# A change to a kernel

A Trainium2 kernel in raw Bass. Each change is traced through the code before it is run; then its result is given, and at the end why.

## The inputs

From the reference program:

~~~python
kernel_name = 'mk_gnn_preln_d1_gnn_r8_e717e5'
_drawn_inputs = setup_inputs
def setup_inputs(seed: int=0):
    np.random.seed(seed)
    _w = jnp.asarray
    def _rec_inputs():
        import jax
        import jax.numpy as jnp
        _gk = jax.random.key(seed)
        x = -0.0003713 + 1 * jax.random.normal(jax.random.fold_in(_gk, 1), (6250, 128), jnp.float32)
        _s = jax.random.randint(jax.random.fold_in(_gk, 2), (100000,), 0, 6250, jnp.int32)
        _d = jax.random.randint(jax.random.fold_in(_gk, 3), (100000,), 0, 6250, jnp.int32)
        _loop = jnp.arange(6250, dtype=jnp.int32)
        src = jnp.concatenate([_s, _d, _loop])
        dst = jnp.concatenate([_d, _s, _loop])
        _o = jnp.argsort(dst, stable=True)
        src = src[_o]
        dst = dst[_o]
        edge_attr_64 = 0.000155561 + 1.00019 * jax.random.normal(jax.random.fold_in(_gk, 11), (206250, 64), jnp.float32)
        return (x, src, dst, edge_attr_64)
    x, src, dst, edge_attr_64 = _rec_inputs()
    def _L0_gnn_setup():
        import jax, jax.numpy as jnp
        import numpy as np
        N, E, D, ED = (12500, 75000, 128, 64)
        RMS_EPS = 1.1920929e-07
        DEG_POWER = 0.5
        key = jax.random.key(seed)
        ks = jax.random.split(key, 12)
        s = 0.05
        return {'x': jax.random.normal(ks[0], (N, D), jnp.float32), 'edge_index': jax.random.randint(ks[1], (2, E), 0, N, jnp.int32), 'edge_attr': jax.random.normal(ks[2], (E, ED), jnp.float32), 'W1n': jax.random.normal(ks[3], (D, D), jnp.float32) * s, 'b1n': jnp.zeros((D,), jnp.float32), 'W2n': jax.random.normal(ks[4], (D, D), jnp.float32) * s, 'b2n': jnp.zeros((D,), jnp.float32), 'W1e': jax.random.normal(ks[5], (ED, D), jnp.float32) * s, 'b1e': jnp.zeros((D,), jnp.float32), 'W2e': jax.random.normal(ks[6], (D, D), jnp.float32) * s, 'b2e': jnp.zeros((D,), jnp.float32), 'gin_eps': jnp.float32(0.0), 'rms_w': jnp.ones((D,), jnp.float32)}
    _L0_gnn_all = _L0_gnn_setup()
    _L0_gnn_in = {k: v for k, v in _L0_gnn_all.items() if k in ('W1n', 'b1n', 'W2n', 'b2n', 'W1e', 'b1e', 'W2e', 'b2e', 'gin_eps', 'rms_w')}
    del _L0_gnn_all
    return {'x': x, 'src': src, 'dst': dst, 'edge_attr_64': edge_attr_64, 'L0_gnn_W1n': _L0_gnn_in['W1n'], 'L0_gnn_b1n': _L0_gnn_in['b1n'], 'L0_gnn_W2n': _L0_gnn_in['W2n'], 'L0_gnn_b2n': _L0_gnn_in['b2n'], 'L0_gnn_W1e': _L0_gnn_in['W1e'], 'L0_gnn_b1e': _L0_gnn_in['b1e'], 'L0_gnn_W2e': _L0_gnn_in['W2e'], 'L0_gnn_b2e': _L0_gnn_in['b2e'], 'L0_gnn_gin_eps': _L0_gnn_in['gin_eps'], 'L0_gnn_rms_w': _L0_gnn_in['rms_w']}
def setup_inputs(seed=0):
    import zlib
    import numpy as np
    out = dict(_drawn_inputs(seed))
    spreads = {'L0_gnn_b1n': (0.0, 1.396),
     'L0_gnn_b2n': (0.0, 0.606),
     'L0_gnn_b1e': (0.0, 2.0),
     'L0_gnn_b2e': (0.0, 2.0),
     'L0_gnn_rms_w': (1.0, 0.2)}
    factors = {'edge_attr_64': 8.0, 'L0_gnn_W1e': 8.0, 'L0_gnn_W2e': 3.995}
    for name, (base, spread) in spreads.items():
        noise = np.random.default_rng([zlib.crc32(name.encode()), seed]).standard_normal(out[name].shape)
        drawn = base * np.exp(spread * noise) if base else spread * noise
        out[name] = jnp.asarray(drawn.astype(out[name].dtype))
    for name, factor in factors.items():
        out[name] = (out[name] * factor).astype(out[name].dtype)
    return out
~~~

## The kernel

This version passes the check below. Parts that the changes do not touch are left out, as marked.

~~~python
import concourse.bass as bass
from concourse import mybir
from contextlib import ExitStack
F32 = mybir.dt.float32
F16 = mybir.dt.float16
BF16 = mybir.dt.bfloat16
I32 = mybir.dt.int32
I16 = mybir.dt.int16
ALU = mybir.AluOpType
ACT = mybir.ActivationFunctionType
AX = mybir.AxisListType
N, E, D, ED = 6250, 206250, 128, 64
NB = 128
NBLK = -(-N // NB)
# ... lines 15 to 35 stand in the diff
LOW_RUNS = [-(-256 * (LOOKS[p + 1] - LOOKS[p]) // (2 * LOW_ROWS)) * 2 for p in range(NPH)]
# ... lines 37 to 64 stand in the diff
XW = ROW + D
SLICE = 7
DVE_SLICES = 2
J = 2 * S
assert J * DT == S * TS and DC <= 128
DIV, SHIFT = 2675, 17
assert all(n * DIV >> SHIFT == n // NBLK and n * DIV < 2 ** 24 for n in range(NB * NBLK))
ACCW = N + 2 * WIN
ROWP = -(-S * LOW_STEP // 128)
MASKED = -4096.0
# ... lines 75 to 80 stand in the diff
    ctx = ExitStack()
    with ctx:
        def sb(name, shape, dt=F32):
            return ctx.enter_context(nc.sbuf_tensor(name, shape, dt))
        def sem(name, scope=ctx):
            return scope.enter_context(nc.semaphore(name))
        table = nc.dram_tensor("node_rows", (NP, ROW), F32).ap()
        s_kp = nc.dram_tensor("s_kp", (1, NBLK, NB), F32).ap()
        low_src = nc.dram_tensor("low_src", (128, ROWP), F16).ap()
        acc = sb("acc", [128, ACCW])
        t_words = sb("t_words", [128, NBLK * D])
        rel_s = sb("rel_s", [128, S, TS], I16)
        rel_d = sb("rel_d", [128, S, TD])
        lo_h = sb("lo_h", [128, S, TD], F16)
        iota_l = sb("iota_l", [128, 128, LB], F16)
        hi_f = sb("hi_f", [128, S, TD])
        code = sb("code", [128, S, TD])
        s_parts = sb("s_parts", [128, LK], F16)
        off = sb("off", [128, 3, S])
        base_f = sb("base_f", [1, 2 * S])
        base_i = sb("base_i", [1, 2 * S], I32)
        npass_i = sb("npass_i", [1, 2], I32)
# ... lines 103 to 108 stand in the diff
        w1n = sb("w1n", [D, D])
        w2n = sb("w2n", [D, D])
# ... lines 111 to 114 left out
        eps1 = sb("eps1", [128, 1])
        bias_split = sb("bias_split", [128, 2, 4 * D], BF16)
# ... lines 117 to 123 stand in the diff
        iota_h = sb("iota_h", [128, NBLK])
        idx = sb("idx", [128, S, TG], I32)
        part_f = sb("part_f", [128, 1])
        win_pos = sb("win_pos", [128, 2])
        ones = sb("ones", [128, 128])
        stat = sb("stat", [128, 6, NBLK])
# ... lines 130 to 135 left out
        extreme = sb("extreme", [128, 8])
        outside = sb("outside", [128, 8], BF16)
        arena = sb("arena", [128, 30100])
        bank2 = [ctx.enter_context(nc.psum_tensor(f"bank{2 * i}_{2 * i + 1}", [128, 1024], F32)) for i in range(4)]
        bank = [bank2[i // 2][:, i % 2 * 512:i % 2 * 512 + 512] for i in range(8)]
        T16 = t_words[:, :].bitcast(F16).rearrange("p (k f) -> p k f", k=NBLK)
# ... lines 142 to 180 left out
        halves = [(0, 4 * SLICE), (4 * SLICE, NBLK)]
        def per_node(ap, p0=0, p1=128):
# ... lines 183 to 191 stand in the diff
        loop.idx = idx
        loop.edge_rows = take(2, TG, XW).rearrange("p (u t w) -> p u t w", u=2, t=TG)
        attr_words = take(2 * TS // 2 * 128)
        loop.attr = attr_words.rearrange("p (u q e) -> p u q e", u=2, q=TS // 2)
        loop.early_s = attr_words[:, 0:EARLY * NB].rearrange("p (k n) -> p k n", n=NB)
        loop.early_rows = attr_words[:, EARLY * NB:EARLY * (NB + ROW)].rearrange("p (k d) -> p k d", d=ROW)
        epilogue_from = o[0]
        loop.r_d = take(TD, D).rearrange("p (t d) -> p t d", t=TD)
        strip_words = take(2 * NBLK * XC // 2)
        loop.strip = strip_words.bitcast(F16).rearrange("p (u k c) -> p u k c", u=2, k=NBLK)
        loop.scratch = strip_words[:, 0:S * TD].rearrange("p (s t) -> p s t", s=S)
        loop.low_b = take(2 * LOW_STEP // 2).bitcast(F16).rearrange("p (u e) -> p u e", u=2)
        loop.low_t = take(RL * LOW_OUT // 2).bitcast(F16).rearrange("p (r e) -> p r e", r=RL)
        loop.code_oh = take(PB * 2 * NBLK * WS // 2).bitcast(F16).rearrange("p (u t k w) -> p u t k w", u=PB, t=2, w=WS)
        loop.low_oh = take(2 * LB * 128 // 2).bitcast(F16).rearrange("p (u n t) -> p u n t", u=2, t=LB)
        loop.match_d = take(GW * TD // 2).bitcast(F16).rearrange("p (w t) -> p w t", t=TD)
        loop.match_g = take(GW * TG // 2).bitcast(F16).rearrange("p (w t) -> p w t", t=TG)
        loop.sel_d = take(TD, GW).rearrange("p (t w) -> p t w", t=TD)
        loop.sel_g = take(TG, GW).rearrange("p (t w) -> p t w", t=TG)
        loop.s_d = take(2, TD).rearrange("p (u t) -> p u t", u=2)
        loop.place = take(3, WIN).rearrange("p (a n) -> p a n", a=3)
        loop.sum_g = take(2 * D)
        loop.sum_d = take(D)
        loop.sum_x = take(D)
        loop.turned = take(2 * WIN)
        loop.picked = take(4 * NBLK)
# ... lines 218 to 225 left out
        def begin_sync(sp):
            sp.dma_start(dst_e.bitcast(I32), t["dst_e"]).then_inc(dst_in, 16)
            sp.dma_start(heads.bitcast(I32), t["heads"].broadcast_to((128, S * TS))).then_inc(heads_in, 16)
            sp.dma_start(head_off.bitcast(I32), t["head_off"]).then_inc(edge_in, 16)
            sp.dma_start(base_b.bitcast(I32), t["base"].broadcast_to((128, 2 * S))).then_inc(edge_in, 16)
# ... lines 231 to 266 left out
        def begin_scalar(act):
# ... lines 268 to 271 left out
            for j, (k0, k1) in enumerate(slices):
                if k0 >= halves[1][0]:
                    act.wait_ge(x_in[j], 16)
                    for k in range(k0, k1):
                        ins = nc.scalar.activation(rows[:, k, 1:ROW], x_sb[:, k, :], ACT.Copy, accum_out=stat[:, 0, k:k + 1])
            ins.then_inc(summed_x, 1)
            act.wait_ge(mean_ready, 1)
            for k in range(*halves[1]):
                ins = nc.scalar.activation(rows[:, k, 1:ROW], x_sb[:, k, :], ACT.Square, bias=stat[:, 1, k:k + 1],
                                           accum_out=stat[:, 2, k:k + 1])
            ins.then_inc(summed_sq, 1)
# ... lines 283 to 287 left out
            for j, (k0, k1) in enumerate(slices):
                for k in range(k0, k1):
                    ins = nc.scalar.activation(rows[:, k, 1:ROW], x_sb[:, k, :], ACT.Relu, bias=stat[:, 4, k:k + 1],
                                               scale=stat[:, 3, k:k + 1])
                ins.then_inc(normed, 1)
# ... lines 293 to 297 left out
            nc.scalar.activation(s_rows[0:NBLK, :], bank[3][0:NBLK, 0:NB], ACT.Copy).then_inc(s_kept, 1)
            act.wait_ge(scale_s, 1)
            for k in range(slices[DVE_SLICES][0], NBLK):
                nc.scalar.activation(scaled_rows[:, k, :], rows[:, k, 1:ROW], ACT.Copy, scale=stat[:, 0, k:k + 1]).then_inc(scaled_late, 1)
            for j, (k0, k1) in enumerate(slices):
# ... lines 303 to 307 left out
                if k1 * D > 2 * S * TS:
                    act.wait_ge(low_src_out, 16)
                nc.scalar.activation(T16[:, k0:k1, 0:D], scaled_rows[:, k0:k1, :], ACT.Copy).then_inc(high_part, 1)
        def begin_gpsimd(pool):
            def numbers(out, pattern, channel=0):
                nc.gpsimd.iota(out, pattern=pattern, base=0, channel_multiplier=channel,
# ... lines 314 to 320 stand in the diff
            numbers(iota_h[:, :], [[1, NBLK]])
            numbers(iota_c[:, :], [[1, CW]])
            numbers(iota_l[:, :, :], [[1, 128], [0, LB]])
            left = E - 1 - 128 * (TILES - 1)
            for out, ready in ((steps_of(rel, TS), rel_ready), (rel_s, rel_s_ready)):
                pool.wait_ge(ready, 1)
                nc.gpsimd.memset(out[:, S - SHORT:S, TS - 1:TS], MASKED).then_inc(masked, 1)
# ... lines 328 to 330 left out
                if ready is rel_ready:
                    pool.wait_ge(based, 1)
                    nc.gpsimd.memset(acc[:, :], 0.0).then_inc(acc_clear, 1)
# ... lines 334 to 336 left out
            pool.wait_ge(scaled_late, 2 * SLICE)
            pool.wait_ge(stored, 16)
# ... lines 339 to 347 stand in the diff
                pe.wait_ge(oh_ready, p + 1)
                for j in range(J):
                    mm = nc.tensor.matmul(bank[5][0:DC, j:j + 1], tile_oh[:, j, :, :].rearrange("p w t -> p (w t)"), ones_bf[:, 0:1],
                                          start=True, stop=True)
                mm.then_inc(counted, 1)
                pe.wait_ge(spread_ready, p + 1)
                for j in range(J):
                    mm = nc.tensor.matmul(bank[7][:, 0:NBLK], low_of[0:DC, :, j], high_of[0:DC, :, j], start=False, stop=j == J - 1,
                                          skip_group_check=True)
                mm.then_inc(placed, 1)
            pe.wait_ge(zeros_ready, 1)
            nc.tensor.matmul(bank[7][:, 0:NBLK], zeros_bf[:, :], zeros_bf[:, 0:NBLK], start=True, stop=True).then_inc(placed, 1)
# ... lines 360 to 364 left out
            nc.tensor.transpose(bank[3][0:NBLK, 0:NB], stat[:, 1, :], ident[:, :]).then_inc(s_turned, 1)
            pe.wait_ge(split_in, 16 * 12)
            pe.wait_ge(dve_done, 1)
        def begin_vector(v):
            n, n_roots = [0], [0]
            def step(ins):
                n[0] += 1
                ins.then_inc(dve, 1)
                v.wait_ge(dve, n[0])
            nc.vector.memset(ones_bf[:, :], 1.0)
            nc.vector.memset(outside[:, :], 0.0)
# ... lines 376 to 384 stand in the diff
            nc.vector.tensor_copy(tile_pos[:, :], pos_i[:, 1:2])
            nc.vector.tensor_copy(win_pos[:, 1:2], pos_i[:, 2:3])
            step(nc.vector.tensor_copy(stat[:, 5, 4:5], pos_i[:, 0:1]))
            nc.vector.scalar_tensor_tensor(out=win_pos[:, 0:1], in0=stat[:, 5, 4:5], scalar=-float(W), in1=part_f[:, :],
                                           op0=ALU.mult, op1=ALU.add)
# ... lines 390 to 402 left out
            nc.vector.tensor_tensor(off[:, 0:2, :], off_v[:, 0:2, :], base_v[:, 0:1, :].broadcast_to((128, 2, S)), ALU.subtract)
            step(nc.vector.tensor_tensor(off[:, 2, :], off_v[:, 2, :], base_v[:, 1, :], ALU.subtract))
            flat_o = off[:, :, :].rearrange("p a s -> p (a s)")
# ... lines 406 to 416 stand in the diff
                    ins = nc.vector.bn_stats(bn[:, k, :], x_sb[:, k, :])
                step(ins)
# ... lines 419 to 451 left out
            def offsets():
                inverse_root(stat[:, 3, :], stat[:, 2, :], stat[:, 0, :])
                nc.vector.tensor_tensor(stat[:, 4, :], stat[:, 1, :], stat[:, 3, :], ALU.mult).then_inc(scale_ready, 1)
            def inverse_root(root, of, a):
# ... lines 456 to 460 left out
                step(nc.vector.tensor_scalar(a, a, -0.5, 1.5, ALU.mult, ALU.add))
# ... lines 462 to 464 left out
            late = slice(*halves[1])
            v.wait_ge(summed_x, 1)
# ... lines 467 to 473 stand in the diff
            nc.vector.scalar_tensor_tensor(out=rel, in0=heads, scalar=penalty[:, 0:1], in1=rel, op0=ALU.mult,
                                           op1=ALU.add).then_inc(rel_ready, 1)
            nc.vector.tensor_scalar(nid_f[:, :], head_off[:, 3 * S:5 * S], fast[:, 0:1], tile_pos[:, 0:1], ALU.mult, ALU.add)
            v.wait_ge(masked, MASKS // 2)
            nc.vector.tensor_scalar(rel_d[:, :, :], steps_of(rel, TS)[:, :, 0:TD], MID, None, ALU.add).then_inc(npass_ready, 1)
            def degree_pass(p):
                m = [0]
                def pass_step(ins):
                    m[0] += 1
                    ins.then_inc(deg_step, 1)
# ... lines 484 to 487 left out
                for w in range(W):
                    ins = nc.vector.tensor_scalar(tile_oh[:, :, w, :], rel_t, float(w) - MID, None, ALU.is_equal)
                ins.then_inc(oh_ready, 1)
# ... lines 491 to 502 left out
                nc.vector.tensor_tensor(high_of[0:DC, :, :], high_of[0:DC, :, :],
                                        nid_h[0:DC, 2, :].unsqueeze(1).broadcast_to((DC, NBLK, J)), ALU.mult).then_inc(spread_ready, 1)
# ... lines 505 to 528 left out
            for (out, _), (a, h) in zip(by_group(rel_flat, heads), by_group(dst_e, heads)):
                ins = nc.vector.tensor_tensor(out, a, h, ALU.subtract)
# ... lines 531 to 571 left out
        begin_gpsimd(nc.gpsimd)
        begin_tensor(nc.tensor)
        begin_vector(nc.vector)
# ... lines 575 to 581 stand in the diff
             squared, ms_ready, rms_ready, inverse, normed, y_ready, stored) = split_sems(
                "h_turned weighted combined hidden_ps hidden_ready mlp_ps out_ready "
                "squared_out ms_ready rms_ready inverse normed_out y_ready stored_out", st)
            G = 4
            GROUPS = -(-NBLK // G)
            CHUNK = 2
# ... lines 588 to 603 left out
            def live(e):
                return 0 <= e < GROUPS
# ... lines 606 to 616 left out
            def _(pe):
                def turn_rows(e):
# ... lines 619 to 623 left out
                    for g in range(n):
                        mm = nc.tensor.transpose(hT_b[u][:, g, :], row(e * G + g), ident[:, :])
# ... lines 626 to 632 left out
                def mlp(e):
# ... lines 634 to 638 left out
                    for g in range(n):
                        mm = nc.tensor.matmul(mlp_b[u][:, g, :], hidT[:, u, g, :], w2n[:, :], start=False, stop=g == n - 1)
# ... lines 641 to 649 left out
            def _(act):
# ... lines 651 to 656 left out
                def square(e):
                    act.wait_ge(out_ready, e + 1)
                    for g in range(blocks(e)):
                        ins = nc.scalar.activation(squares[:, e % 2, g, :], row(e * G + g), ACT.Square,
                                                   accum_out=norm[:, 0, e % 4, g:g + 1])
                    ins.then_inc(squared, 1)
                def root(e):
                    here = norm[:, 1, e % 4, 0:blocks(e)]
# ... lines 665 to 674 left out
            def _(v):
# ... lines 676 to 681 left out
                def finish(e):
# ... lines 683 to 686 left out
                    for g in range(n):
                        out = row(e * G + g)
                        ins = nc.vector.scalar_tensor_tensor(out=out, in0=out, scalar=norm[:, 2, e % 4, g:g + 1], in1=rmsw_b[:, :],
# ... lines 690 to 732 left out
            def _(sp):
                def load(q):
                    here = slice(q * CHUNK * G, min(NBLK, (q + 1) * CHUNK * G))
                    sp.dma_start(s_b[:, here, :], s_kp[:, here, :].broadcast_to((128, here.stop - here.start, NB))).then_inc(s_in[q], 16)
                    sp.dma_start(rows_of(here.start, here.stop), per_node(table)[:, here, :]).then_inc(rows_in[q], 16)
                def load_x(q):
                    here = slice(q * CHUNK * G, min(NBLK, (q + 1) * CHUNK * G))
# ... lines 740 to 746 left out
                for e in range(GROUPS):
# ... lines 748 to 750 left out
                    if e * G < PREST:
                        p, k0, k1 = OUT_PARTS[-1][1], e * G, min(PREST, e * G + G)
                        sp.dma_start(t["out"][p * NBLK + k0:p * NBLK + k1, :].unsqueeze(0), x_sb[p:p + 1, k0:k1, :]).then_inc(stored, 16)
# ... lines 754 to 756 left out
def clear(nc, sems):
    nc.all_engine_barrier()
    engines = [nc.sync, nc.scalar, nc.vector, nc.gpsimd, nc.tensor]
    for i, s in enumerate(sems):
# ... lines 761 to 767 left out
def units(k):
    return (UNITS_D + UNITS_G)[k][1]
def pairs_of(p):
    first = sum(units(k) for k in range(PHASES[p][0])) // 2
# ... lines 772 to 777 stand in the diff
    for c in range(-1, S + 2):
        one(c, c % 2)
def encode(nc, part, code, hi_f, rel_d, inside, step):
    if part == 0:
        nc.vector.tensor_scalar(inside, rel_d[:, :, :], 0.0, None, ALU.is_ge)
        step(nc.vector.scalar_tensor_tensor(out=code[:, :, :], in0=hi_f[:, :, :], scalar=float(W), in1=rel_d[:, :, :],
                                            op0=ALU.mult, op1=ALU.add))
    if part == 1:
        step(nc.vector.scalar_tensor_tensor(out=inside, in0=rel_d[:, :, :], scalar=float(W), in1=inside, op0=ALU.is_lt, op1=ALU.mult))
    if part == 2:
        step(nc.vector.scalar_tensor_tensor(out=code[:, :, :], in0=code[:, :, :], scalar=1.0, in1=inside, op0=ALU.add, op1=ALU.mult))
    if part == 3:
        step(nc.vector.tensor_scalar(code[:, :, :], code[:, :, :], -1.0, None, ALU.add))
def column(c):
    return c if isinstance(c, int) else bass.ds(c, 1)
def load_numbers(sp, t, loop, loaded):
    sp.dma_start(loop.idx.rearrange("p s t -> p (s t)"), t["src_g"]).then_inc(loaded, 16)
def low_of_step(low_src, c):
    run = low_src.rearrange("p r -> (p r)")[c * LOW_STEP:(c + 1) * LOW_STEP]
    return run.unsqueeze(0).broadcast_to((128, LOW_STEP))
# ... lines 798 to 804 stand in the diff
    sel_d, sel_g, s_d, idx, place = loop.sel_d, loop.sel_g, loop.s_d, loop.idx, loop.place
    match_d, match_g = loop.match_d, loop.match_g
    sum_g, sum_d, sum_x, turned = loop.sum_g, loop.sum_d, loop.sum_x, loop.turned
    with ExitStack() as st:
# ... lines 809 to 814 left out
        codes_ready = known("codes_ready")
# ... lines 816 to 830 left out
        tile_ps = known("tile_ps")
        strip_ready = known("strip_ready")
        x_ps = known("x_ps")
        x_ready = known("x_ready")
# ... lines 835 to 843 left out
        pair_bank = bank2[2]
# ... lines 845 to 848 left out
        def pass_sync(sp):
            def one(c, u):
# ... lines 851 to 862 left out
                sp.dma_start(low_b[:, u, :], low_of_step(low_src, c)).then_inc(low_in[u], 16)
# ... lines 864 to 868 left out
            sp.dma_start(loop.early_s, s_kp[:, 0:EARLY, :].broadcast_to((128, EARLY, NB))).then_inc(early_in, 16)
            sp.dma_start(loop.early_rows, table.rearrange("(p k) d -> p k d", k=NBLK)[:, 0:EARLY, :]).then_inc(early_in, 16)
# ... lines 871 to 874 left out
        def pass_gpsimd(pool):
            def one(c, u):
                if not live(c):
                    return
                for i in range(UG):
                    if not (isinstance(c, int) and c < 2):
                        pool.wait_ge(summed_g, (c - 2) * UG + (i + 1))
# ... lines 882 to 891 stand in the diff
            steps(pool, one)
            for u in range(2):
# ... lines 894 to 896 left out
        def pass_tensor(pe):
            def edge_mlp(c, u, p):
# ... lines 899 to 907 left out
                for j, pair in enumerate(pairs):
                    for odd in range(2):
                        rowsof = slice(odd * ED, odd * ED + ED)
                        at = odd * 512 + j * D
                        mm = nc.tensor.matmul(z_bank[:, at:at + D], attr[rowsof, u, pair, :], w1e[rowsof, :],
                                              start=False, stop=j == len(pairs) - 1)
                mm.then_inc(z_ps, 1)
            def look(c, p):
                first, last = LOOKS[p], LOOKS[p + 1]
# ... lines 917 to 919 left out
                for k in range(first, last):
                    for j in range(2):
                        nth = 2 * (k - first) + j
                        at = nth * NBLK
                        for part in range(2):
                            mm = nc.tensor.matmul(look_ps[:, at:at + NBLK], low_t[:, (c * NPH + p) % RL, nth * 128:(nth + 1) * 128],
                                                  s_parts[:, part * NBLK:(part + 1) * NBLK], start=part == 0, stop=part == 1)
                mm.then_inc(looked, 1)
            def sum_dense(c, k):
                pe.wait_ge(sel_d_ready, c * UD + (k + 1))
                pe.wait_ge(r_ready, c * U + (k + 1))
                if k == 0 and not (isinstance(c, int) and c < 1):
                    pe.wait_ge(sum_d_ready, c)
                    pe.wait_ge(sum_g_ready, c)
# ... lines 934 to 940 stand in the diff
                pe.wait_ge(r_ready, c * U + (UD + i + 1))
                if i == 0:
                    pe.wait_ge(sum_d_ready, c + 1)
                first, n = UNITS_G[i]
                for g in range(n):
                    mm = nc.tensor.matmul(sum_g_ps[g * GW:(g + 1) * GW, :], sel_g[:, first + g, :], edge_rows[:, u, first + g, 1:XW],
                                          start=i == 0, stop=i == UG - 1, tile_position=(0, g * GW))
                mm.then_inc(summed_g, 1)
            def count_pair(c, u, p):
                pe.wait_ge(pair_ready, c * NA + (p + 1))
# ... lines 951 to 957 stand in the diff
                    pe.wait_ge(strip_ready, 2 * (c * NA + NA))
                    if not (isinstance(c, int) and c < 1):
                        pe.wait_ge(x_ready, c * 2)
                for k in range(k0, k1):
                    mm = nc.tensor.matmul(x_sum[0:XC, 0:2 * D], strip[:, u, k, :], T16[:, k, :],
                                          start=k == 0, stop=k == NBLK - 1)
                if k1 == NBLK:
                    mm.then_inc(x_ps, 1)
# ... lines 966 to 974 left out
            def window_gathered(c):
                pe.wait_ge(turned_ready, c + 1)
                nc.tensor.matmul(win_g, w2e[:, :], turned[:, WIN:2 * WIN], start=True, stop=False)
                nc.tensor.matmul(win_g, sum_g[:, 0:D], place[:, 2, :], start=False, stop=True).then_inc(win_g_ps, 1)
            def window_dense(c):
                pe.wait_ge(x_ready, c * 2 + 2)
                nc.tensor.matmul(win_d, w2e[:, :], turned[:, 0:WIN], start=True, stop=False)
                nc.tensor.matmul(win_d, sum_x[0:XC, :], place[0:XC, 0, :], start=False, stop=True).then_inc(win_d_ps, 1)
            def one(c, u):
                for p in range(NPH):
                    last = p == NPH - 1
# ... lines 986 to 988 left out
                        for i in range(UG):
                            sum_gathered(c - 1, 1 - u, i)
# ... lines 991 to 997 stand in the diff
                    if c == S and p == 0:
                        spread_rows(c - 1, 1 - u, 0, NBLK)
                    elif c < S and live(c - 1) and SPREAD_AT[p] < SPREAD_AT[p + 1]:
                        spread_rows(c - 1, 1 - u, SPREAD_AT[p], SPREAD_AT[p + 1])
# ... lines 1002 to 1011 left out
        def pass_scalar(act):
            def relu(c, u, k):
# ... lines 1014 to 1016 left out
                if k < UD:
                    first, n = UNITS_D[k]
                    if not (isinstance(c, int) and c < 1):
                        act.wait_ge(summed_d, (c - 1) * UD + (k + 1))
                    out = r_d[:, first:first + n, :]
                else:
                    first, n = UNITS_G[k - UD]
                    if not (isinstance(c, int) and c < 2):
                        act.wait_ge(summed_g, (c - 2) * UG + (k - UD + 1))
# ... lines 1026 to 1029 left out
            def keep_counts(c, u, p):
                for j in range(2):
                    act.wait_ge(tile_ps, 2 * (c * NA + p) + (j + 1))
                    if p == 0 and j == 0 and not (isinstance(c, int) and c < 2):
                        act.wait_ge(x_ps, c - 1)
                    tile = 2 * p + j
                    nc.scalar.activation(strip[:, u, :, tile * W:tile * W + W],
                                         pair_bank[:, j * 512:j * 512 + CW].rearrange("p (k w) -> p k w", w=W), ACT.Copy).then_inc(strip_ready, 1)
            def one(c, u):
# ... lines 1039 to 1045 left out
                if live(c - 1):
                    act.wait_ge(summed_d, c * UD)
# ... lines 1048 to 1050 left out
                for p in range(NPH):
# ... lines 1052 to 1056 left out
                    if live(c):
                        if p > 0:
                            keep_counts(c, u, 2 * p)
# ... lines 1060 to 1066 stand in the diff
                if p == 0 and c >= 2:
                    v.wait_ge(low_in[u], (c - u) * 8)
# ... lines 1069 to 1071 left out
                nc.vector.tensor_scalar(low_t[:, (c * NPH + p) % RL, 0:LOW_ROWS * run].rearrange("p (a r) -> p a r", a=LOW_ROWS),
                                        low_b[:, u, LOW_AT[p]:LOW_AT[p + 1]].rearrange("p (a r) -> p a r", a=LOW_ROWS)[:, :, 0:run],
                                        part_f[:, 0:1], None, ALU.is_equal).then_inc(low_t_ready, 1)
            def pair(c, u, p):
                if c * NA + p >= PB:
                    v.wait_ge(tile_ps, 2 * (c * NA + p - PB + 1))
                if 2 * p % LB == 0:
# ... lines 1079 to 1088 stand in the diff
                here = rel_s[:, column(c), first:first + n]
                return nc.vector.tensor_tensor(to, here.unsqueeze(1).broadcast_to((128, GW, n)), iota_r[:, :, 0:n], ALU.is_equal)
            def pick_s(c, u, k):
                v.wait_ge(looked, look_of(c * UL + k))
                for j in range(2):
                    at_slot, at = slice(2 * k + j, 2 * k + j + 1), (2 * (k % 2) + j) * NBLK
                    ins = nc.vector.scalar_tensor_tensor(
                        out=loop.picked[:, at:at + NBLK], in0=iota_h[:, :], scalar=hi_f[:, column(c), at_slot],
                        in1=look_ps[:, at:at + NBLK], op0=ALU.is_equal, op1=ALU.mult, accum_out=s_d[:, u, at_slot])
                ins.then_inc(s_ready, 1)
            def match_dense(c):
                match(match_d[:, :, :], c, 0, TD).then_inc(equal_d, 1)
            def scale_dense(c, u, j):
                first, n = UNITS_D[j]
                here = slice(first, first + n)
                v.wait_ge(s_ready, c * UL + UL)
                v.wait_ge(equal_d, c + 1)
                if not (isinstance(c, int) and c < 1):
                    v.wait_ge(summed_d, (c - 1) * UD + (j + 1))
                nc.vector.tensor_tensor(sel_d[:, here, :], match_d[:, :, here].rearrange("p w t -> p t w"),
                                        s_d[:, u, here].unsqueeze(2).broadcast_to((128, n, GW)), ALU.mult).then_inc(sel_d_ready, 1)
            def match_gathered(c):
                match(match_g[:, :, :], c, TD, TG).then_inc(equal_g, 1)
            def scale_gathered(c, u, i):
                first, n = UNITS_G[i]
                here = slice(first, first + n)
# ... lines 1115 to 1118 left out
                nc.vector.tensor_tensor(sel_g[:, here, :], match_g[:, :, here].rearrange("p w t -> p t w"),
                                        edge_rows[:, u, here, 0:1].broadcast_to((128, n, GW)), ALU.mult).then_inc(sel_g_ready, 1)
# ... lines 1121 to 1123 left out
            def add_windows(c):
# ... lines 1125 to 1128 left out
                nc.vector.tensor_tensor(acc[:, bass.ds(base_g, WIN)], acc[:, bass.ds(base_g, WIN)], win_g, ALU.add).then_inc(added, 1)
                v.wait_ge(added, c * 2 + 1)
                nc.vector.tensor_tensor(acc[:, bass.ds(base_d, WIN)], acc[:, bass.ds(base_d, WIN)], win_d, ALU.add).then_inc(added, 1)
            def keep_x(c):
# ... lines 1133 to 1139 stand in the diff
            def places(c):
# ... lines 1141 to 1147 stand in the diff
                n[0] += 1
                ins.then_inc(codes_ready, 1)
                v.wait_ge(codes_ready, n[0])
# ... lines 1151 to 1153 left out
            def one(c, u):
                for p in range(NPH):
                    last = p == NPH - 1
# ... lines 1157 to 1162 left out
                    if live(c + 1) and not last:
                        turn_low(c + 1, 1 - u, p + 1)
                    if live(c + 2) and last:
                        turn_low(c + 2, u, 0)
                    if live(c - 1) and p == 0:
# ... lines 1168 to 1174 stand in the diff
                    if live(c) and p == 1:
                        match_dense(c)
# ... lines 1177 to 1205 left out
def kernel(**inputs):
# ... lines 1207 to 1229 left out
    dense = src[tile_of_slot[:, :TD]]
# ... lines 1231 to 1258 left out
~~~

## The check

Each version is built for the chip and then run in the instruction-level simulator with its race detector on. The run must end, and the outputs must be finite and agree with the reference within bounds. A version can fail by a data race, a semaphore race, a deadlock, NaN or inf, wrong values, a read of memory that it has not written, or a refusal by the build. The simulator fills memory that was never written with NaN and refuses most reads of bytes that still belong to an earlier tile.

## Change 1, to the kernel above

~~~diff
--- before.py
+++ after.py
@@ -15,21 +15,21 @@
 NP = 128 * NBLK
 OUT_PARTS = [(0, 112), (112, N // NBLK)]
 PREST = N - N // NBLK * NBLK
-WIN = 128
-TD, TG = 18, 16
+WIN = 96
+TD, TG = 20, 16
 TS = TD + TG
-LOOKS = [0, 2, 4, 6, 8, 9]
-UNITS_D = [(0, 4), (4, 4), (8, 4), (12, 4), (16, 2)]
+LOOKS = [0, 2, 4, 6, 8, 10]
+UNITS_D = [(0, 4), (4, 4), (8, 4), (12, 4), (16, 4)]
 UNITS_G = [(0, 4), (4, 4), (8, 4), (12, 4)]
 UD, UG = len(UNITS_D), len(UNITS_G)
 U = UD + UG
 PHASES = [(0, 1), (2, 3), (4, 5), (6, 7), (8,)]
 NPH = len(PHASES)
-SPREAD_AT = [0, 8, 10, 24, 38, 49]
+SPREAD_AT = [0, 10, 12, 27, 42, 49]
 UL = TD // 2
 RL = 2
 PB = 3
-GROUP_AT = [0, 5, 10, 14]
+GROUP_AT = [0, 5, 10, 15]
 GROUP_G = [0, 4, 8, 12]
 TILES = -(-E // 128)
 LOW_ROWS, LOW_GAP = 3, 2
@@ -37,28 +37,28 @@
 LOW_AT = [sum(LOW_ROWS * (run + LOW_GAP) for run in LOW_RUNS[:p]) for p in range(NPH + 1)]
 LOW_STEP = LOW_AT[NPH]
 LOW_OUT = LOW_ROWS * max(LOW_RUNS)
-S = -(-TILES // (TS - 1)) - 1
+S = -(-TILES // TS)
 SHORT = S * TS - TILES
 assert 0 < SHORT <= S
 FIRST_TILE = [c * TS - max(0, c - (S - SHORT)) for c in range(S + 1)]
-SLOTS_D = [(g, i) for i in range(4) for g in range(4)] + [(0, 4), (1, 4)]
+SLOTS_D = [(g, i) for i in range(5) for g in range(4)]
 SLOTS_G = [(g, i) for i in range(4) for g in range(4)]
 TILE_D, TILE_G = [GROUP_AT[g] + i for g, i in SLOTS_D], [TD + GROUP_G[g] + i for g, i in SLOTS_G]
 assert TILE_G[-1] == TS - 1
 LAST_SLOT = (TILE_D + TILE_G).index(TS - 2)
 AP = 3
-ATTR_PAIRS = [0, 8, 15, 17]
+ATTR_PAIRS = [0, 8, 16, 18]
 ATTR_PHASES = [0, 2, 4, 5]
-W = 7
+W = 6
 DT = TS // 2
 DC = DT * W
 GW = 32
 CW = NBLK * W
-WS = W + 1
+WS = 8
 XC = TD * W
 NPASS = -(-N // W)
 NA = TD // 2
-LB = 6
+LB = 10
 LK = 2 * NBLK
 SCALE_S = 2.0 ** 15
 ROW = 1 + D
@@ -75,6 +75,7 @@
 EARLY = 16
 MID = (W - 1) / 2
 MASKS = 4
+CHECKS = 6
 EPS_LN = 1e-5
 EPS_RMS = 1.1920929e-07
 def build(nc, t):
@@ -103,6 +104,7 @@
         npass_f = sb("npass_f", [128, 1])
         fast = sb("fast", [128, 1])
         penalty = sb("penalty", [128, 1])
+        drop = sb("drop", [128, 1])
         x_scale = sb("x_scale", [128, 2])
         w1e = sb("w1e", [2 * ED, D])
         w2e = sb("w2e", [D, D])
@@ -117,7 +119,7 @@
         ones_bf = sb("ones_bf", [128, 128], BF16)
         zeros_bf = sb("zeros_bf", [1, 128], BF16)
         ident = sb("ident", [128, 128])
-        iota = sb("iota", [128, WIN])
+        iota = sb("iota", [128, 128])
         iota_s = sb("iota_s", [128, GW])
         iota_r = sb("iota_r", [128, GW, TD], F16)
         iota_c = sb("iota_c", [128, CW], F16)
@@ -183,9 +185,8 @@
             return ap[p0 * NBLK:p1 * NBLK, :].rearrange("(p k) d -> p k d", k=NBLK)
         def by_group(a, of_heads):
             a, h = steps_of(a, TS), steps_of(of_heads, TS)
-            dense, rest = a[:, :, 0:16].rearrange("p s (i g) -> p s i g", g=4), a[:, :, TD:TS].rearrange("p s (i g) -> p s i g", g=4)
-            return [(dense, h[:, :, 0:4].unsqueeze(2).broadcast_to((128, S, 4, 4))),
-                    (a[:, :, 16:TD], h[:, :, 0:2]),
+            dense, rest = a[:, :, 0:TD].rearrange("p s (i g) -> p s i g", g=4), a[:, :, TD:TS].rearrange("p s (i g) -> p s i g", g=4)
+            return [(dense, h[:, :, 0:4].unsqueeze(2).broadcast_to((128, S, 5, 4))),
                     (rest, h[:, :, TD:TD + 4].unsqueeze(2).broadcast_to((128, S, 4, 4)))]
         o[0] = 0
         loop = LoopBuffers()
@@ -314,7 +315,7 @@
                                allow_small_or_imprecise_dtypes=True).then_inc(consts, 1)
             numbers(part_f[:, :], [[0, 1]], 1)
             nc.gpsimd.memset(ones[:, :], 1.0).then_inc(consts, 1)
-            numbers(iota[:, :], [[1, WIN]])
+            numbers(iota[:, :], [[1, 128]])
             pool.wait_ge(consts, 3)
             nc.gpsimd.affine_select(out=ident[:, :], in_=ones[:, :], compare_op=ALU.is_equal, fill=0.0, base=0,
                                     pattern=[[-1, 128]], channel_multiplier=1).then_inc(consts, 1)
@@ -339,9 +340,9 @@
         def begin_tensor(pe):
             pe.wait_ge(consts, 4)
             pe.wait_ge(found, 1)
-            for j in range(5):
-                mm = nc.tensor.matmul(bank[4][:, 0:1], ones_bf[:, :], outside[:, j:j + 1], start=j == 0, stop=j == 4)
-            mm.then_inc(total_ready, 1)
+            for j in range(CHECKS):
+                nc.tensor.matmul(bank[4][:, 0:1], ones_bf[:, :], outside[:, j:j + 1], start=j == 0, stop=j == CHECKS - 1)
+            nc.tensor.matmul(bank[5][:, 0:1], ones_bf[:, :], outside[:, CHECKS:CHECKS + 1], start=True, stop=True).then_inc(total_ready, 1)
             pe.wait_ge(w_in, 16 * 9)
             nc.tensor.matmul(bank[6][:, 0:1], w1n[:, :], b2e_col[:, :], start=True, stop=True).then_inc(b1n_ps, 1)
             def degree_pass(p):
@@ -376,9 +377,9 @@
             nc.vector.memset(zeros_bf[:, :], 0.0).then_inc(zeros_ready, 1)
             v.wait_ge(consts, 1)
             pos_i = stat[:, 5, 0:4].bitcast(I32)
-            nc.vector.tensor_scalar(stat[:, 5, 4:5], part_f[:, :], 9363.0, None, ALU.mult)
+            nc.vector.tensor_scalar(stat[:, 5, 4:5], part_f[:, :], float(-(-65536 // W)), None, ALU.mult)
             nc.vector.tensor_copy(pos_i[:, 2:3], part_f[:, :])
-            step(nc.vector.tensor_scalar(stat[:, 5, 5:6], part_f[:, :], 3856.0, None, ALU.mult))
+            step(nc.vector.tensor_scalar(stat[:, 5, 5:6], part_f[:, :], float(-(-65536 // DT)), None, ALU.mult))
             step(nc.vector.tensor_copy(pos_i[:, 0:2], stat[:, 5, 4:6]))
             nc.vector.tensor_scalar(pos_i[:, 2:3], pos_i[:, 2:3], GW - 1, None, ALU.bitwise_and)
             step(nc.vector.tensor_scalar(pos_i[:, 0:2], pos_i[:, 0:2], 16, None, ALU.arith_shift_right))
@@ -406,11 +407,13 @@
             nc.vector.tensor_reduce(extreme[:, 1:2], in_group, AX.X, ALU.min)
             nc.vector.tensor_reduce(extreme[:, 4:5], in_group, AX.X, ALU.max)
             nc.vector.tensor_reduce(extreme[:, 2:3], flat_o, AX.X, ALU.min)
-            step(nc.vector.tensor_reduce(extreme[:, 3:4], flat_o, AX.X, ALU.max))
-            for j, (limit, op) in enumerate(((W / 2, ALU.is_gt), (0.0, ALU.is_lt), (0.0, ALU.is_lt),
-                                             (float(WIN - GW + 1), ALU.is_ge), (float(GW - W), ALU.is_gt))):
-                ins = nc.vector.tensor_scalar(outside[:, j:j + 1], extreme[:, j:j + 1], limit, None, op)
-            ins.then_inc(found, 1)
+            nc.vector.tensor_reduce(extreme[:, 5:6], off[:, 0, :], AX.X, ALU.max)
+            step(nc.vector.tensor_reduce(extreme[:, 3:4], off[:, 1:3, :].rearrange("p a s -> p (a s)"), AX.X, ALU.max))
+            for j, (limit, op) in enumerate(((2 * W - 0.5 - MID, ALU.is_gt), (0.0, ALU.is_lt), (0.0, ALU.is_lt),
+                                             (float(WIN - GW), ALU.is_gt), (float(GW - 2 * W), ALU.is_gt),
+                                             (float(WIN - W), ALU.is_gt))):
+                nc.vector.tensor_scalar(outside[:, j:j + 1], extreme[:, j:j + 1], limit, None, op)
+            nc.vector.tensor_scalar(outside[:, CHECKS:CHECKS + 1], extreme[:, 0:1], W / 2, None, ALU.is_gt).then_inc(found, 1)
             def statistics(j):
                 v.wait_ge(x_in[j], 16)
                 for k in range(*slices[j]):
@@ -467,7 +470,10 @@
             nc.vector.tensor_scalar(stat[:, 1, late], stat[:, 0, late], -1.0 / D, None, ALU.mult).then_inc(mean_ready, 1)
             v.wait_ge(total_ready, 1)
             step(nc.vector.tensor_scalar(fast[:, :], bank[4][:, 0:1], 0.0, None, ALU.is_equal))
-            step(nc.vector.tensor_scalar(npass_f[:, :], fast[:, :], float(1 - NPASS), float(NPASS), ALU.mult, ALU.add))
+            step(nc.vector.tensor_scalar(npass_f[:, :], bank[5][:, 0:1], 0.0, float(NPASS - 2), ALU.is_equal, ALU.add))
+            step(nc.vector.tensor_tensor(npass_f[:, :], npass_f[:, :], fast[:, :], ALU.mult))
+            step(nc.vector.tensor_scalar(npass_f[:, :], npass_f[:, :], -1.0, float(NPASS), ALU.mult, ALU.add))
+            nc.vector.tensor_scalar(drop[:, :], fast[:, :], MASKED, -float(W), ALU.mult, ALU.add)
             step(nc.vector.tensor_scalar(penalty[:, :], fast[:, :], -1.0, 1.0, ALU.mult, ALU.add))
             nc.vector.tensor_copy(npass_i[:, 0:1], npass_f[0:1, :])
             step(nc.vector.tensor_copy(npass_i[:, 1:2], npass_f[0:1, :]))
@@ -575,7 +581,7 @@
         nc.scalar.wait_ge(npass_ready, 1)
         n_pass = nc.values_load(npass_i[0:1, 1:2], min_val=1, max_val=NPASS)
         with nc.Fori(0, n_pass) as _:
-            edge_pass(nc, t, loop, table, s_kp, low_src, T16, acc, rel_s, rel_d, lo_h, iota_l, hi_f, code, s_parts, off, base_f, base_i,
+            edge_pass(nc, t, loop, table, s_kp, low_src, T16, acc, rel_s, rel_d, lo_h, iota_l, hi_f, code, s_parts, off, drop, base_f, base_i,
                       x_scale, w1e, w2e, bias_split, ones_bf, iota, iota_r, iota_c, iota_h, part_f, bank, bank2)
         with ExitStack() as st:
             (h_turned, weighted, combined, hidden_ps, hidden_ready, mlp_ps, out_ready,
@@ -772,6 +778,8 @@
     return range(first, first + sum(units(k) for k in PHASES[p]) // 2)
 def look_of(pair):
     return pair // UL * NPH + pair % UL // 2 + 1
+def low_set(c, p):
+    return (c * (TD // LB) + 2 * p // LB) % 2
 def live(c):
     return not isinstance(c, int) or 0 <= c < S
 def steps(eng, one):
@@ -798,7 +806,7 @@
 def load_low(sp, loop, low_src, loaded):
     for c in range(2):
         sp.dma_start(loop.low_b[:, c, :], low_of_step(low_src, c)).then_inc(loaded, 16)
-def edge_pass(nc, t, loop, table, s_kp, low_src, T16, acc, rel_s, rel_d, lo_h, iota_l, hi_f, code, s_parts, off, base_f, base_i,
+def edge_pass(nc, t, loop, table, s_kp, low_src, T16, acc, rel_s, rel_d, lo_h, iota_l, hi_f, code, s_parts, off, drop, base_f, base_i,
               x_scale, w1e, w2e, bias_split, ones_bf, iota, iota_r, iota_c, iota_h, part_f, bank, bank2):
     edge_rows, attr, r_d, strip = loop.edge_rows, loop.attr, loop.r_d, loop.strip
     low_b, low_t, code_oh, low_oh = loop.low_b, loop.low_t, loop.code_oh, loop.low_oh
@@ -882,10 +890,11 @@
                         pool.sem_inc(slot_free, 1)
                     for j in fetched(c, i):
                         if c > 0:
+                            after = (c - 1) * NA + j // 2 * NA // (TG // 2)
                             if j % 2:
-                                pool.wait_ge(tile_ps, 2 * ((c - 1) * NA + (j // 2 + 6)))
+                                pool.wait_ge(tile_ps, 2 * (after + 6))
                             else:
-                                pool.wait_ge(strip_ready, 2 * ((c - 1) * NA + (j // 2 + 5)))
+                                pool.wait_ge(strip_ready, 2 * (after + 5))
                         nc.gpsimd.indirect_dma_start(
                             out=edge_rows[:, u, j, 0:ROW], out_offset=None, in_=table,
                             in_offset=bass.IndirectOffsetOnAxis(ap=idx[:, c, j:j + 1], axis=0)).then_inc(gathered[u][i], 16)
@@ -934,7 +943,7 @@
                 first, n = UNITS_D[k]
                 for g in range(n):
                     mm = nc.tensor.matmul(sum_d_ps[g * GW:(g + 1) * GW, :], sel_d[:, first + g, :], r_d[:, first + g, :],
-                                          start=k == 0, stop=k == UD - 1 - g // 2, tile_position=(0, g * GW))
+                                          start=k == 0, stop=k == UD - 1, tile_position=(0, g * GW))
                 mm.then_inc(summed_d, 1)
             def sum_gathered(c, u, i):
                 pe.wait_ge(sel_g_ready, c * UG + (i + 1))
@@ -951,7 +960,7 @@
                 for j in range(2):
                     if not (isinstance(c, int) and c * NA + p < 1):
                         pe.wait_ge(strip_ready, 2 * (c * NA + p - 1) + (j + 1))
-                    nc.tensor.matmul(pair_bank[:, j * 512:j * 512 + CW], low_oh[:, (u + 2 * p // LB) % 2, :, 2 * p % LB + j], code_oh[:, p % PB, j, :, 0:W],
+                    nc.tensor.matmul(pair_bank[:, j * 512:j * 512 + CW], low_oh[:, low_set(c, p), :, 2 * p % LB + j], code_oh[:, (c * NA + p) % PB, j, :, 0:W],
                                      start=True, stop=True).then_inc(tile_ps, 1)
             def spread_rows(c, u, k0, k1):
                 if k0 == 0:
@@ -991,7 +1000,7 @@
                     if live(c) and last:
                         for k in range(UD):
                             sum_dense(c, k)
-                    if live(c) and not last:
+                    if live(c):
                         count_pair(c, u, 2 * p + 1)
                     if live(c + 1):
                         look(c + 1, p)
@@ -1060,7 +1069,7 @@
                         relu(c, u, 2 * p)
                         if p < NPH - 1:
                             relu(c, u, 2 * p + 1)
-                            keep_counts(c, u, 2 * p + 1)
+                        keep_counts(c, u, 2 * p + 1)
             steps(act, one)
         def pass_vector(v):
             def turn_low(c, u, p):
@@ -1079,10 +1088,10 @@
                     here = lo_h[:, column(c), 2 * p:2 * p + LB]
                     if not isinstance(c, int):
                         here = here.rearrange("p o t -> p (o t)")
-                    nc.vector.tensor_tensor(low_oh[:, (u + 2 * p // LB) % 2, :, :], here.unsqueeze(1).broadcast_to((128, 128, LB)),
+                    nc.vector.tensor_tensor(low_oh[:, low_set(c, p), :, :], here.unsqueeze(1).broadcast_to((128, 128, LB)),
                                             iota_l[:, :, :], ALU.is_equal)
                 for j in range(2):
-                    ins = nc.vector.tensor_scalar(code_oh[:, p % PB, j, :, 0:W], iota_c[:, :].rearrange("p (k w) -> p k w", w=W), code[:, column(c), 2 * p + j:2 * p + j + 1],
+                    ins = nc.vector.tensor_scalar(code_oh[:, (c * NA + p) % PB, j, :, 0:W], iota_c[:, :].rearrange("p (k w) -> p k w", w=W), code[:, column(c), 2 * p + j:2 * p + j + 1],
                                                   None, ALU.is_equal)
                 ins.then_inc(pair_ready, 1)
             def match(to, c, first, n):
@@ -1133,7 +1142,7 @@
                 v.wait_ge(x_ps, c + 1)
                 if not (isinstance(c, int) and c < 1):
                     v.wait_ge(win_d_ps, c)
-                nc.vector.tensor_scalar(place[:, 0, :], iota[:, :], off[:, 0, column(c)].unsqueeze(1) if isinstance(c, int)
+                nc.vector.tensor_scalar(place[:, 0, :], iota[:, 0:WIN], off[:, 0, column(c)].unsqueeze(1) if isinstance(c, int)
                                         else off[:, 0, column(c)], x_scale[:, 1:2], ALU.is_equal, ALU.mult).then_inc(x_ready, 1)
                 nc.vector.tensor_reduce(sum_x[0:XC, :], x_sum[0:XC, 0:2 * D].rearrange("p (a d) -> p d a", a=2), AX.X,
                                         ALU.add).then_inc(x_ready, 1)
@@ -1141,7 +1150,7 @@
                 if not (isinstance(c, int) and c < 1):
                     v.wait_ge(win_g_ps, c)
                 for a, scale in ((1, 1.0 / SCALE_S), (2, 1.0)):
-                    nc.vector.tensor_scalar(place[:, a, :], iota[:, :], off[:, a, column(c)].unsqueeze(1) if isinstance(c, int)
+                    nc.vector.tensor_scalar(place[:, a, :], iota[:, 0:WIN], off[:, a, column(c)].unsqueeze(1) if isinstance(c, int)
                                             else off[:, a, column(c)], scale, ALU.is_equal, ALU.mult).then_inc(place_ready, 1)
             n = [0]
             def step(ins):
@@ -1168,7 +1177,7 @@
                         scale_gathered(c - 1, 1 - u, 2)
                         scale_gathered(c - 1, 1 - u, 3)
                     if c == S and p == 0:
-                        nc.vector.tensor_scalar(rel_s[:, :, :], rel_s[:, :, :], float(-W), None, ALU.add)
+                        nc.vector.tensor_scalar(rel_s[:, :, :], rel_s[:, :, :], drop[:, 0:1], None, ALU.add)
                         step(nc.vector.tensor_scalar(rel_d[:, :, :], rel_d[:, :, :], float(-W), None, ALU.add))
                         for part in range(4):
                             encode(nc, part, code, hi_f, rel_d, loop.scratch, step)
~~~

### Trace

1. Hunks in diff order.
- Constants: WIN 96, TD 20, TS 36, a fifth tile in every dense group, LOOKS to 10, W 6, LB 10, S by plain ceiling.
- CHECKS = 6. New SBUF `drop` [128,1]. `iota` fixed at 128 columns. `by_group` has one dense block of 5x4.
- Start of TensorE: six checks go into bank 4 and one into bank 5. VectorE: new reciprocals, `extreme[5]`, seven `outside` columns, a new `npass_f` formula, `drop`.
- `edge_pass` takes `drop`. `low_set` is new. The Pool gather waits are rescaled. `stop` of `sum_dense` changes.
- `count_pair` and `keep_counts` now run for pair 2p+1 in the last phase too. `low_oh` and `code_oh` are indexed by global pair. `place` reads `iota[:, 0:WIN]`. `rel_s` gets `drop` added.

2. Shapes. TILES = ceil(206250/128) = 1612. S = ceil(1612/36) = 45 and SHORT = 1620-1612 = 8, so `0 < SHORT <= S` holds. J = 90 and DT = 18, giving J*DT = 1620 = S*TS. DC = 108 and XC = 120, both at most 128. CW = 294 fits a bank. SLOTS_D has 20 entries; the last dense tile is 15+4 = 19, and TILE_G ends at 20+12+3 = 35 = TS-1. Units: pairs per phase are 4,4,4,4,2, summing to 18; the boundaries at ATTR_PHASES 2, 4 and 5 are 8, 16 and 18, matching ATTR_PAIRS.

3. Space. LOW_RUNS is ceil(512/6)*2 = 172 for each phase, so LOW_STEP = 5*522 = 2610. The loop's takes are 4128+4608+2560+5880+2610+516+1176+1280+320+256+640+512+40+288+256+128+128+192+196 = 25714 words, below 30100. `scratch` needs 900 words of the strip's 5880. `early_rows` ends at 16*257 = 4112, within 4608. Outside the arena the largest growth is `iota_l`, +1024 bytes, offset partly by `acc`, -256. The printed allocations come to about 204 KB of the roughly 208 KiB usable. The left-out ones are small constants as far as their neighbours show, but a total cannot be closed.

4. Reciprocals. ceil(65536/6) = 10923 with 6*10923 = 65538. At partition 127 the accumulated excess is about 42, far below one step of 10923, so the shift gives p//6. 3641*18 = 65538 works likewise. 127*10923 is below 2^24, hence exact in fp32.

5. Checks. `outside` has 8 columns and 7 are used. `extreme[5]` is written before the stepped reduce of column 3, so the step orders it. `found` is on the last VectorE write. TensorE writes bank 4, then bank 5, and `total_ready` is on the bank 5 matmul; the Trainium skill's TensorE page says matmuls complete in program order, so both sums are in. Does the degree pass overwrite bank 5 too early? It waits `oh_ready`, which VectorE increments after reading bank 5 for `npass_f`. Ordered.

6. `npass_f`: bank 5 zero gives 1+NPASS-2 = NPASS-1, and with fast = 1 the result is 1. Non-zero with fast = 1 gives NPASS-(NPASS-2) = 2. Fast = 0 gives NPASS. Each dependency is stepped. The limit 12-0.5-2.5 = 9 admits the centred value 8.5, node 11 of a two-pass tile; W/2 = 3 admits 2.5. Correct.

7. Does the narrower window break the data? A node has mean degree 33. The fourth group starts 15 tiles in, 1920/33 = 58 nodes, deviation about 1.3; the limit is 64. In-group heads are about 512/33 = 15.5 against 20. Tile 19 sits near 73.7, against 90. All leave margin. A tile spanning seven nodes needs five inner degrees summing to at most 126 against a mean of 165: rare, and handled by pass two. The host code building `head_off` is left out.

8. Pass two. `drop` = -4096-6 in fast mode. Masked `rel_s` reaches about -8198, inside int16, so no selector matches again and the MLP terms are not added twice. `rel_d` drops by 6 and the counts take nodes 6 to 11. `drop` is written before the stepped `penalty`, and read at c = S only. Its [128,1] fp32 scalar is legal for VectorE.

9. `steps` runs `for c in range(-1, S + 2)`, so c is a Python integer and `(c * NA + p) % PB` is a constant. Old NA = 9 was divisible by 3; with NA = 10, `p % PB` would have broken at step ends: pair 9 of c is slot 0 and pair 0 of c+1 would be slot 0 too. With the global index, c = 0 p = 9 uses slot 0 and c = 1 p = 0 uses slot 1. `v.wait_ge(tile_ps, 2 * (c * NA + p - PB + 1))` for pair 10 waits 16, so pair 7, the last user of slot 1, is finished. Writer and reader use the same expression.

10. `low_set` = (2c + 2p//10) % 2: pairs 0-4 use set 0 and pairs 5-9 use set 1. Writing set 0 at pair 10 waits for pairs up to 7; its last reader was pair 4. Writing set 1 at pair 15 waits for pairs up to 12; its last reader was pair 9. The slice at p = 5 is 10:20 and the inner index reaches 9. Closed.

11. Pair 9. TensorE: `sum_dense` for all k, then `count_pair(c, u, 9)`. ScalarE: keep 8, relu 8, keep 9. `sum_dense` needs relus 0 to 4, which lie earlier. The bank guard waits `strip_ready` of pair 8. `spread_rows` waits 2*(10c+10), now reached by keep 9. VectorE's `pair` 9 waits only for pairs up to 6, so no cycle follows from that wait. Where VectorE calls `pair(…, 9)` and `pick_s` 9 is left out; `scale_dense` needs s_ready 10c+10. If those calls were missing TensorE would wait for ever, but no printed line shows that.

12. `look_of`: pair 9 gives 9//2+1 = 5, pair 10 gives 6; NPH = 5 agrees. `look` uses nth 0 to 3 and reaches column 196. The `low_t` slot runs over a continuous count mod 2, and odd S does not disturb it. `low_in`: c = 44, u = 0 waits 352 = 22*16, for the reloads at c = 2..44 even: 22 of them. Correct.

13. Pool waits. j//2*10//8 gives 0,1,2,3,5,6,7,8. The largest wait is pair (c-1)*10+14, pair 4 of step c inclusive of its count 14. Those rows are used by `sum_gathered(c)` in step c+1, so the gather does not feed the pairs it waits for. At c = 44 the wait is at most 2*444, below 900.

14. `sum_dense`: every unit has n = 4, so each group's last matmul is k = 4, and `stop=k == UD - 1` closes all four. `place` reads 96 of 128 `iota` columns into 96-wide slots.

15. Weighing: no printed line fails. The riskiest access is the `code_oh`/`low_oh` reuse across step boundaries, closed by the `tile_ps` wait in `pair`. What remains is the left-out VectorE dispatch of pair 9, a possible hang with no printed evidence. The forecast is a pass.

Verdict before the run: it passes the check (chance of passing: 77 in 100).

### Result

The version failed with a data race.

~~~text
RaceCondition: Single-core race (core 0)
WRITE(arena) without proper synchronization with prior op READ(arena) which is PE instruction #8981, but this WRITE is only synchronized with PE instructions through #8978.
Prior Instruction I-20090 :  PE Matmult wait:S[x_ready]>=88 out=[dt.float32@bank2_3_set+512:[[1024, 120], [1, 256]]] in=[dt.float16@t_words_set:[[12544, 128], [1, 256]], dt.float16@arena_set+30784:[[60200, 128], [1, 120]]] start_tensor_calc=True stop_tensor_calc=False tile_size=(128, 128) tile_position=(0, 0) 
Current Instruction I-26802 : DVE TensorScalarPtr wait:S[codes_ready]>=1 out=[dt.float32@arena_set+15392:[[30100, 128], [1, 900]]] in=[dt.float32@rel_d_set:[[900, 128], [1, 900]], 0] op0=AluOpType.is_ge reverse0=False op1=AluOpType.bypass reverse1=False apply_transpose=False is_tensor_scalar_addr=False is_scalar_tensor_tensor=False is_tensor_tensor_scan=False negate_second_output=False 
~~~

## Trying a fix

The message names VectorE's `is_ge` write of 900 words at arena word 15392, which is `inside` of `encode` at `c == S`, in `loop.scratch`. The unordered read is TensorE #8981, which reads `strip` from fp16 element 30784, the same word 15392. It is the first matmul of `spread_rows(c - 1, 1 - u, 0, NBLK)`, since `x_ready>=88` is 2*44. `scratch` lies at the start of half 0 of `strip`. The old S was 48, so step 47 read half 1 there. The line `S = -(-TILES // TS)` gives 45, so step 44 reads half 0. A repair has to put this scratch in half S % 2. A wait for `x_ps` might block if `keep_x` of step 43 comes later on VectorE, in unprinted code. Leaving `loop.scratch` itself in place protects any use of it before the loop.

~~~diff
--- before.py
+++ after.py
@@ -202,4 +202,6 @@
         loop.strip = strip_words.bitcast(F16).rearrange("p (u k c) -> p u k c", u=2, k=NBLK)
         loop.scratch = strip_words[:, 0:S * TD].rearrange("p (s t) -> p s t", s=S)
+        spare = S % 2 * NBLK * XC // 2
+        loop.spare = strip_words[:, spare:spare + S * TD].rearrange("p (s t) -> p s t", s=S)
         loop.low_b = take(2 * LOW_STEP // 2).bitcast(F16).rearrange("p (u e) -> p u e", u=2)
         loop.low_t = take(RL * LOW_OUT // 2).bitcast(F16).rearrange("p (r e) -> p r e", r=RL)
@@ -1181,5 +1183,5 @@
                         step(nc.vector.tensor_scalar(rel_d[:, :, :], rel_d[:, :, :], float(-W), None, ALU.add))
                         for part in range(4):
-                            encode(nc, part, code, hi_f, rel_d, loop.scratch, step)
+                            encode(nc, part, code, hi_f, rel_d, loop.spare, step)
                     if live(c) and p == 1:
                         match_dense(c)
~~~

The new scratch takes words 2940 to 3839 of the 5880 in the strip, which is half 1. Its last reader is `spread_rows` of step 43, issued before the `sum_gathered` matmuls of step 44. The message's synchronisation through #8978 reaches the last matmul of that `spread_rows`, so that reader is covered. No space is added. The remaining risk is another slip with odd S in unprinted code, or a fault in the later part of the kernel that this stop hid. Chance of passing: 77 in 100.

The patched version passed the check.

The patched version passed, though it was not run on a chip. This confirms that the overlap was the fault and that `loop.spare` in half 1 is free at that point; it does not show that a wait would block. The patch cures the fault: it adds no wait and gives up nothing of the change. A wait for `x_ps` before `encode` was the other place; the try's doubt about it rests on left-out lines, as does its reading of what #8978 covers. The try's "A repair has to put this scratch in half S % 2" is too strict: any bytes that are free at that point, or a write ordered after the reads, would also meet the rule.

## Why change 1 failed

The deciding rule is the message's: a write must be synchronized with the prior read of the same bytes. The Trainium skill's architecture page calls unsynchronized access to the same memory a real hazard, so a chip could multiply by overwritten counts (not run). Before the change no wait protected the last `spread_rows`; an even step count alone kept its half away from the scratch.

The trace in hindsight. Step 3 went wrong: "`scratch` needs 900 words of the strip's 5880" checked size only. It assumed that the strip is idle when VectorE borrows it. Step 2 had S = 45, and step 12 even remarked on odd S, but only for `low_t`. No step set `loop.scratch` beside `spread_rows(c - 1, 1 - u, 0, NBLK)` under the same `c` and `p`, where the printed lines show the overlap.

Step 3 also miscounted `edge_rows`: `XW = ROW + D` is 257, so it takes 2*16*257 = 8224 words, not 4128. The loop's sum is 29810, not 25714, still below 30100; 8224+4608+2560 is the word offset of the strip that the message gives. Step 8 followed the same end-of-pass block and never asked where `inside` lies. Step 15 therefore named the wrong riskiest access, and its "no printed line fails" was false. Step 13 named its pair one too high in the numbering from 0 that steps 9 to 12 use: a count of (c-1)*10+14 ends with pair 3 of step c. Its conclusion does not turn on this.

To carry over. When a change alters the number of steps of a double-buffered loop, recompute which half the last step uses, and compare it with any scratch laid over a fixed half and written while that half may still be read. Either the bytes must differ or the write must be ordered after the last read.
